# A change to a kernel

A Trainium2 kernel in raw Bass. Each change is traced through the code before it is run; then its result is given, and at the end why.

## The inputs

From the reference program:

~~~python
kernel_name = 'mk_flamingo_gated_d1_seqx_r4_45ef9e'
~~~

The reference program's inputs, by name, type and shape:

~~~text
x: float32 [4, 512, 512]
ctx_1024: float32 [4, 512, 256]
g_xattn: float32 [1]
g_ffn: float32 [1]
L0_xattn_in_proj_w: float32 [512, 256]
L0_xattn_conv_w: float32 [512, 1, 4]
L0_xattn_conv_b: float32 [512]
L0_xattn_x_proj_w: float32 [48, 512]
L0_xattn_dt_proj_w: float32 [512, 16]
L0_xattn_dt_proj_b: float32 [512]
L0_xattn_A_log: float32 [512, 16]
L0_xattn_D: float32 [512]
L0_ffn_w1: float32 [2048, 512]
L0_ffn_w2: float32 [2048, 512]
L0_ffn_w3: float32 [512, 2048]
~~~

## The kernel

This version passes the check below. Parts that the changes do not touch are left out, as marked.

~~~python
from contextlib import ExitStack
import concourse.bass as bass
from concourse import mybir
from concourse.alu_op_type import AluOpType as ALU
ACT = mybir.ActivationFunctionType
AX = mybir.AxisListType
F32 = mybir.dt.float32
BF16 = mybir.dt.bfloat16
F8 = mybir.dt.float8e4
F16 = mybir.dt.float16
P = 128
NB, L, DM = 4, 512, 512
DC = 256
NS, RANK = 16, 16
NE = DM // P
KC = DC // P
FF = 2048
KF = FF // P
NCH = FF // 512
TAPS = 4
WCOLS = DM * FF // P
GN = 2
STEPS = NS // GN
PER = NE * STEPS
ALL = NB * PER
NH = 6
LEAD = 4
MAGIC = 12582912.0
# ... lines 29 to 34 stand in the diff
NW = 3 * WCOLS // WC
SPLIT = (2, 3)
HALF = L // 2
END = 13
SLOTS = ALL - LEAD + 1
TILE = (38, 44, 50, 56, 70, 76, 82, 88, 94, 100, 106, 112, 118, 124, 130, 136)
def tile_slot(i):
    return TILE[i]
# ... lines 43 to 47 left out
class Line:
# ... lines 49 to 51 left out
    def did(self, ins, mark=None):
        ins.then_inc(self.sem, self.step)
        self.n += self.step
        if mark is not None:
            self.at[mark] = self.n
    def now(self):
        return self.sem, self.n
    def of(self, mark):
        return self.sem, self.at[mark] if self.known else self.at.get(mark, self.step)
def build(nc, book, x, ctx_t, in_w, xp_w, dt_w, weights, consts, out):
    u_dram = nc.dram_tensor("u_scratch", [NB, P, NE, L], F32).ap()
    xd_dram = nc.dram_tensor("xd_scratch", [NB, ROWS, L], F32).ap()
    with ExitStack() as ctx:
        def sb(name, shape, dt=F32):
            return ctx.enter_context(nc.sbuf_tensor(name, shape, dt))
# ... lines 67 to 70 left out
        def loads(name):
            return Line(sem("d_" + name), book, name, 16)
        wqa = sb("wq", [P, 12288])
        bb, cc = sb("bb", [P, NS, L]), sb("cc", [P, NS, L])
        hh = [sb(f"hh{i}", [P, GN, L]) for i in range(NH)]
        pair_a = sb("pair", [P, 6, L])
        xin, gbuf = sb("xin", [P, NE, L]), sb("gbuf", [P, NE, L])
        stage_a = sb("stage", [P, WC])
        room = sb("room", [P, 6912])
        cst = sb("cst", [P, 96])
        ident, ones = sb("ident", [P, P]), sb("ones", [P, P])
        diag_d = sb("diag_d", [P, NE, P])
# ... lines 83 to 88 stand in the diff
        def view(of, at, *shape):
            n = 1
            for m in shape:
                n *= m
            v = of[:, at:at + n]
            if len(shape) == 2:
                v = v.rearrange("p (a b) -> p a b", a=shape[0])
            if len(shape) == 3:
                v = v.rearrange("p (a b c) -> p a b c", a=shape[0], b=shape[1])
            return v
        wq = wqa[:, 0:3 * WCOLS // 4].bitcast(F8).rearrange("p (a b) -> p a b", a=3)
        u_s = view(wqa, 4096, NE, L)
        xd, xdt = view(wqa, 8192, 512), view(wqa, 8704, 512)
        xpad0 = [view(wqa, 4096 + 516 * e, 516) for e in range(NE)]
        acc0 = [view(stage_a, 512 * e, 512) for e in range(NE)]
        dt2, u2, du2 = [[pair_a[:, 2 * i, :], pair_a[:, 2 * i + 1, :],
                         view(wqa, 9216 + 1024 * i, L), view(wqa, 9728 + 1024 * i, L)] for i in range(3)]
        spare = view(hh[NH - 2].rearrange("p a b -> p (a b)"), 0, 512)
        pick = view(hh[NH - 1].rearrange("p a b -> p (a b)"), 0, NB, P)
        ctx_sb = [view(room, 0, KC, L), view(wqa, 7168, KC, L)]
        ipw = view(room, 1024, KC, DM)
        diag_w = view(room, 2048, NE, TAPS, P)
        xpad = [view(room, 4096 + 516 * i, 516) for i in range(2)]
        vbuf = [view(room, 5128 + 512 * i, 512) for i in range(2)]
        x2 = [view(room, 0, NE, L), view(stage_a, 0, NE, L)]
# ... lines 114 to 121 stand in the diff
                 view(room, 2048, WC), view(room, 4096, WC), view(wqa, 3 * WCOLS // 4, WC)]
        cw = cst[:, 0:16].rearrange("p (e k) -> p e k", e=NE)
        cb, dskip = cst[:, 16:20], cst[:, 24:28]
        a_neg = cst[:, 28:92].rearrange("p (e n) -> p e n", e=NE)
# ... lines 126 to 134 left out
        wsum, wtot, wmean, winv = small(NW), small(3), small(3), small(3)
# ... lines 136 to 145 left out
        d_const, d_in, d_x = loads("consts"), loads("in"), loads("x")
        d_w = [loads("in_w_first"), loads("in_w_rest")]
        d_ctx0 = [loads("ctx_first"), loads("ctx_second")]
        d_ctx = [loads("ctx_even"), loads("ctx_odd")]
        d_u = [loads("u_even"), loads("u_odd")]
        d_stage = [loads(f"stage{i}") for i in range(6)]
        d_bw, d_dt = loads("bw"), loads("dt_rows")
# ... lines 153 to 158 stand in the diff
        FV, FA, FP = line("front_vector"), line("front_scalar"), line("front_tensor")
        GV, GA, GP = line("softplus_vector"), line("softplus_scalar"), line("dt_proj_tensor")
        HA = line("state_scalar")
        CV = line("vector_products")
        BV, BP = line("first_products"), line("first_rows_of_b")
        ZV, ZA, ZG, ZP = line("z_vector"), line("z_scalar"), line("z_pool"), line("z_tensor")
        WV, WA, WP = line("weight_vector"), line("weight_scalar"), line("weight_tensor")
        YV, YA = line("y_vector"), line("y_scalar")
        MV, MA, MP, MG = line("mlp_vector"), line("mlp_scalar"), line("mlp_tensor"), line("mlp_pool")
        hl = sb("hl", [P, NE, NS])
        heads = sb("heads", [P, GN])
        zero4 = sb("zero4", [P, 4])
# ... lines 171 to 185 left out
        def in_proj(pe, b, e, bank):
            for k in range(KC):
                if b == 0 and e == 0:
                    pe.wait_ge(*d_ctx0[k].of("all"))
                mm = pe.matmul(bank[:, :], ipw[:, k, e * P:(e + 1) * P], ctx_sb[b % 2][:, k, :],
                               start=(k == 0), stop=(k == KC - 1))
            FP.did(mm, ("in", b, e))
        def x_proj(pe, b, e):
            pe.wait_ge(*(FV if b else FA).of(("u", b, e)))
            if b > 1 and e == 0:
                pe.wait_ge(*FA.of(("xd", b - 1)))
                if b == NB - 1:
                    pe.wait_ge(*WV.of("mean"))
            elif b and e == 0:
                pe.wait_ge(*GV.of(("du", NE - 1)))
            mm = pe.matmul(bank_t[0:ROWS, :], xpw[:, e, :], u_at(b, e), start=(e == 0), stop=(e == NE - 1))
            if e == NE - 1:
                FP.did(mm, ("xp", b))
        def dt_bank(g):
            return (bank_a, bank_b, bank_a, bank_t)[g] if g < NE else (bank_a, bank_b)[g % 2]
        def dt_proj(pe, g):
# ... lines 207 to 230 left out
            if b in SPLIT:
                h, p = g // 2 % 2, g % 2
                for j in range(2):
                    q = 2 * p + j
                    mm = pe.matmul(dt_bank(g)[:, HALF * j:HALF * (j + 1)], dtw[:, q * P:(q + 1) * P],
                                   rows[:, HALF * h:HALF * (h + 1)], start=True, stop=True)
            else:
                q = g % NE
                mm = pe.matmul(dt_bank(g)[:, :], dtw[:, q * P:(q + 1) * P], rows[:, :],
# ... lines 240 to 247 left out
        def conv_tensor(pe, b, e):
            pe.wait_ge(*FA.of(("ev", b, e)))
            if b == 1 and e == 0:
                pe.wait_ge(*PV.of("diag_w"))
                pe.wait_ge(*GV.of(("du", 1)))
            for k in range(TAPS):
                mm = pe.matmul(conv_bank(e)[:, :], diag_w[:, e, k, :], xpad[e % 2][:, k:k + L],
# ... lines 255 to 278 left out
        def spread_tensor(pe, n):
            if n == 0:
                pe.wait_ge(*PV.of("pick"))
# ... lines 282 to 294 left out
        def first_front_scalar(act):
            for e in range(NE):
                act.wait_ge(*FP.of(("in", 0, e)))
                if e == 0:
                    act.wait_ge(*PV.of("half"))
# ... lines 300 to 369 left out
        def variance_scalar(act):
            act.wait_ge(*ZV.of("rows"))
            act.wait_ge(*PV.of("consts"))
            ZA.did(act.activation(rstd_h, xmv[:, :, 1], ACT.Identity, bias=eps), "var")
        def z_scales(act, b):
# ... lines 375 to 381 left out
            act.wait_ge(*ZA.now())
# ... lines 383 to 386 left out
        def z_turn_slot(i):
            b, q = i // NE, i % NE
            return z_slot(i) + (1 if b == 0 else 2)
        def z_turned_by(i):
            return i - NE if i < NE * (NB - 1) else i - NE + 1
        def z_turned_in(i):
            return i + NE if i < 2 * NE else i + NE - 1 if 2 * NE < i < 3 * NE + 1 else None
# ... lines 394 to 402 left out
        def z_scalar(act, i):
# ... lines 404 to 416 left out
            act.wait_ge(*ZA.of(("scales", b)))
# ... lines 418 to 422 left out
        def z_vector(v, i):
            v.wait_ge(*ZA.of(("z", i)))
            ZV.did(v.scalar_tensor_tensor(out=z_at(i), in0=(bank_a if i >= NE else bank_b)[:, :], scalar=1.0,
                                          in1=z_at(i), op0=ALU.add, op1=ALU.mult), ("zz", i))
        def z_turn_tensor(pe, i):
# ... lines 428 to 431 left out
            elif b == 0:
                pe.wait_ge(*YV.of(("p", i - 1)))
            else:
                pe.wait_ge(*MA.of(("xqT", z_turned_by(i))))
            for c in range(NE):
                mm = pe.transpose(bank_t[:, c * P:(c + 1) * P], z_at(i)[:, c * P:(c + 1) * P], ident[:, :])
            ZP.did(mm, ("zt", i))
        def z_turn_scalar(act, i):
            act.wait_ge(*ZP.of(("zt", i)))
            if i == NE:
                act.wait_ge(*WV.of("gx"))
            ZA.did(act.activation(gbuf[:, i % NE, :], bank_t[:, :], ACT.Identity, scale=gx_h), ("gT", i))
        def columns(of, q):
# ... lines 445 to 450 left out
        def y_first(v, g):
            v.wait_ge(*ZP.of(("zt", g)))
            v.wait_ge(*YA.of(("y", g)))
            YV.did(v.scalar_tensor_tensor(out=bank_t[:, :], in0=bank_t[:, :], scalar=gx_h, in1=gbuf[:, g, :],
                                          op0=ALU.mult, op1=ALU.mult))
            v.wait_ge(*YV.now())
            YV.did(v.tensor_tensor(columns(x2[0], g), by_rows(bank_t[:, :]), columns(xin, g), ALU.add), ("p", g))
        def gate(v, g):
            b, q = g // NE, g % NE
            v.wait_ge(s_sum, STEPS * (g + 1))
            v.wait_ge(*ZA.of(("gT", g)))
            YV.did(v.tensor_tensor(bank_y[:, :], bank_y[:, :], gbuf[:, q, :], ALU.mult))
            if b in SPLIT:
# ... lines 464 to 467 left out
                v.wait_ge(*YV.now())
                to, rows = [of[:, 2 * h:2 * h + 2, 2 * p * P:2 * (p + 1) * P].rearrange("p c (j d) -> p j c d", j=2)
                            for of in (x2[b % 2], xin)]
                YV.did(v.tensor_tensor(to, bank_y[:, :].rearrange("p (j c d) -> p j c d", j=2, c=2), rows, ALU.add),
                       ("y", g))
                return
            if g == NE:
                v.wait_ge(*WA.of(("sign", NW - 1)))
            v.wait_ge(*YV.now())
            YV.did(v.tensor_tensor(columns(x2[b % 2], q), by_rows(bank_y[:, :]), columns(xin, q), ALU.add), ("y", g))
        def x_done(i):
            b = i // NE
            if b == 0:
                return YV.of(("p", NE - 1))
            return YV.of(("y", NE * b + (1 if b in SPLIT and i % NE < 2 else NE - 1)))
# ... lines 483 to 494 left out
        def weight_sum(act, i):
            s = stage[sum_stage(i)]
            act.wait_ge(*d_stage[sum_stage(i)].of(("sum", i)))
            WA.did(act.activation(s, s, ACT.Abs, accum_out=wsum[:, i:i + 1]), ("sum", i))
        def weight_sum_vector(v, i):
            v.wait_ge(*d_stage[sum_stage(i)].of(("sum", i)))
            WV.did(v.tensor_reduce(wsum[:, i:i + 1], stage[sum_stage(i)], AX.X, ALU.add, apply_absolute_value=True),
                   ("sum", i))
        def weight_total(pe):
            pe.wait_ge(*WA.of(("sum", NW - 2)))
# ... lines 505 to 510 stand in the diff
            v.wait_ge(*WV.now())
            for m in range(3):
# ... lines 513 to 518 stand in the diff
            WV.did(v.tensor_scalar(m1, wmean[:, 0:1], 1e-5 / 127.0, None, ALU.mult))
            WV.did(v.tensor_scalar(m2, wmean[:, 1:2], 1e-5 / 127.0, None, ALU.mult))
            WV.did(v.tensor_scalar(m12h, wmean[:, 0:1], wmean[:, 1:2], 0.5e-10 / (127.0 * 127.0), ALU.mult, ALU.mult))
            WV.did(v.tensor_scalar(g3d, wmean[:, 2:3], gates[:, 1:2], 1.0 / 127.0, ALU.mult, ALU.mult))
            v.wait_ge(*WV.now())
        def weight_round(v, i, k):
# ... lines 525 to 527 left out
            WV.did(v.scalar_tensor_tensor(out=s, in0=s, scalar=winv[:, i // 4:i // 4 + 1],
# ... lines 529 to 532 left out
        def weight_round_scalar(act, i):
            s = stage[round_stage(i)]
            act.wait_ge(*d_stage[round_stage(i)].of(("round", i)))
            act.wait_ge(*WV.of("gx"))
            WA.did(act.activation(s, s, ACT.Identity, bias=magic, scale=winv[:, i // 4:i // 4 + 1]), ("round", i))
        def weight_sign(act, i):
            act.wait_ge(*(WA if rounded_by_scalar(i) else WV).of(("round", i)))
            if i == 4:
                act.wait_ge(*WA.of(("sign", 3)))
# ... lines 542 to 545 left out
            WA.did(act.activation(wq[:, i // 4, c * WC:(c + 1) * WC], stage[round_stage(i)], ACT.Sign, bias=nmagic,
                                 saturate=False),
                   ("sign", i))
# ... lines 549 to 572 left out
        def exp(act, k, parts=(0, 1)):
            b, q, s = where(k)
            g = k // STEPS
            if 0 in parts:
                if k < 2:
                    act.wait_ge(*PV.of("zeros"))
# ... lines 579 to 582 left out
                else:
                    act.wait_ge(s_scan, k - 1)
                if k == 0:
                    act.wait_ge(*PV.of("a_neg"))
# ... lines 587 to 606 left out
        def keep_state(act, k):
            if split(k) and where_split(k)[1] == 0:
# ... lines 609 to 611 left out
                else:
                    act.wait_ge(s_scan, k + 1)
                state = flat(dbank[k % 2] if c_by_vector(k) else hh[k % NH])
                HA.did(act.activation(hl[:, q, n:n + 4], quarters(state)[:, :, HALF - 1], ACT.Copy), k)
        def scan(v, k):
# ... lines 617 to 631 left out
            ins.then_inc(s_scan, 1)
# ... lines 633 to 638 left out
        def times_c_vector(v, k):
            b, q, s = where(k)
            v.wait_ge(s_scan, k + 1)
# ... lines 642 to 654 left out
        def times_c(g_, k):
            b, q, s = where(k)
            g_.wait_ge(s_scan, k + 1)
# ... lines 658 to 673 left out
        def sums(pe, k):
            b, q, s = where(k)
            g = k // STEPS
            if s == 0:
                if g > NE:
                    pe.wait_ge(*YV.of(("y", g - 1)))
                elif g:
                    pe.wait_ge(*YA.of(("y", g - 1)))
                else:
                    pe.wait_ge(*PV.of("diag_d"))
# ... lines 684 to 688 left out
                for c in range(NE):
                    d = 2 * (q % 2) + c // 2 if split(k) else q
                    mm = pe.matmul(bank_y[:, c * P:(c + 1) * P], u2[g % 4][:, c * P:(c + 1) * P], diag_d[:, d, :],
                                   start=(c == 0), stop=False, skip_group_check=True)
                mm.then_inc(s_seed, 1)
# ... lines 694 to 699 left out
            for j in range(2 * NE // parts):
                for c in range(parts):
                    at = (j * parts + c) * P
                    mm = pe.matmul(bank_y[:, (first + c) * P:(first + c + 1) * P], flat(hh[k % NH])[:, at:at + P],
                                   ident[:, :], start=False, stop=(s == STEPS - 1 and at == 7 * P),
                                   is_transpose=True, skip_group_check=True)
            mm.then_inc(s_sum, 1)
        w1q = wq[:, 0, :].rearrange("p (k n) -> p k n", k=NE)
        w2q = wq[:, 1, :].rearrange("p (k n) -> p k n", k=NE)
        w3q = wq[:, 2, :].rearrange("p (k n) -> p k n", k=KF)
        def at_end(i):
            return i >= END
        def bank_ab(i, c):
            return (dbank[0][:, 0, :], dbank[0][:, 1, :]) if at_end(i) and c % 2 else (bank_a, bank_b)
        LAST = NB * NE - 1
        def half_words(bank):
            return bank[:, :].bitcast(F16)
        def bank_x(i):
            return bank_y if i > END else bank_t
        def bank_h(i, r):
            if i == LAST:
                return (bank_t, bank_y, dbank[1][:, 0, :], dbank[0][:, 0, :])[r]
            return dbank[1][:, 0, :] if i >= END - 1 and r else bank_t
        def h16_at(i, half):
            return h_at(i)[:, 2 * half, :].bitcast(F16)
        def hq_part(i, r):
            n = 4 if i == LAST else 8
            return n, (h_at(i)[:, r, 0:256].bitcast(F16) if i == LAST else h16_at(i, r))
        def bank_g(i):
            return dbank[1][:, 1, :] if i >= END - 1 else bank_t
        def h_at(i):
            return hbuf[i % 2]
        def turned(i):
            return tile_slot(i) + 8
        def x2_at(i):
            return x2[i // NE % 2][:, i % NE, :]
        def stats_vector(v, i):
            t = i % NE
            v.wait_ge(*x_done(i))
            MV.did(v.bn_stats(st6[:, t, :], x2_at(i)), ("st", i))
        def aggr_vector(v, i):
# ... lines 741 to 746 stand in the diff
            if i == 0:
                act.wait_ge(*PV.of("consts"))
            MA.did(act.activation(v1[:, t:t + n], mv[:, t:t + n, 1], ACT.Identity, bias=tiny, scale=1e-10 * (1.0 + 1e-6)),
                   ("v1", i))
            MA.did(act.activation(nm[:, t:t + n], mv[:, t:t + n, 0], ACT.Copy, scale=-1.0))
            act.wait_ge(*x_done(i))
# ... lines 753 to 756 left out
        def cfac_pool(g_, i, n):
            t = i % NE
            g_.wait_ge(*MA.of(("v1", i)))
            MG.did(g_.tensor_tensor(cfac[:, t:t + n], v1[:, t:t + n], nhalf[:, 0:n], ALU.pow), ("cfac", i))
        def rows_vector(v, i, n):
# ... lines 762 to 766 left out
            v.wait_ge(*MG.of(("cfac", i)))
# ... lines 768 to 774 left out
        def rows_scalar(act, i, n):
            c = slice(i % NE, i % NE + n)
            act.wait_ge(*MV.of(("amx", i + n - 1)))
            if i == 0:
                act.wait_ge(*WV.of("gx"))
            if at_end(i):
                MA.did(act.activation(sah[:, c], amx[:, c], ACT.Copy, scale=m1), ("sah", i))
                MA.did(act.activation(kk[:, c], amx[:, c], ACT.Copy, scale=m2))
            else:
                act.activation(sah[:, c], amx[:, c], ACT.Copy, scale=m1h)
                MA.did(act.activation(asq[:, c], amx[:, c], ACT.Square), ("sah", i + n - 1))
                act.wait_ge(*MA.now())
                MA.did(act.activation(kk[:, c], asq[:, c], ACT.Copy, scale=m12h))
# ... lines 788 to 795 left out
        def xt_tensor(pe, i):
            pe.wait_ge(*MA.of(("xr", i)))
            if i == END + 1:
                pe.wait_ge(*x_done(i))
# ... lines 800 to 807 stand in the diff
                pe.wait_ge(*ZA.of(("gT", z_turned_in(i - 1))))
            else:
                pe.wait_ge(*MV.of(("out", i - 2)))
            for k in range(NE):
                mm = pe.transpose(half_words(bank_x(i))[:, k * P:(k + 1) * P], xr16[:, k * P:(k + 1) * P], ident16[:, :])
            MP.did(mm, ("xT", i))
        def xqt_scalar(act, i):
            act.wait_ge(*MP.of(("xT", i)))
            MA.did(act.activation(xqT[i % 2].rearrange("p a b -> p (a b)"), half_words(bank_x(i))[:, 0:512], ACT.Identity,
                                  bias=nmagic16), ("xqT", i))
        def chunk_before(i, c):
            if i == END and c == 1:
                return (-1, 0)
            if at_end(i):
                return (i, c - 2) if c >= 2 else (i - 1, c + 2) if i > END else (i - 1, NCH - 1)
            return (i, c - 1) if c else (i - 1, NCH - 1)
        def a_tensor(pe, i, c):
            a, before = bank_ab(i, c)[0], chunk_before(i, c)
            if c == 0:
                pe.wait_ge(*MA.of(("xqT", i)))
                if i == 0:
                    pe.wait_ge(*WA.of(("sign", 7)))
                if z_turned_in(i) is not None:
                    pe.wait_ge(*ZV.of(("zz", z_turned_in(i))))
                if i <= END and pair_before(i) is not None:
                    pe.wait_ge(*GV.of(("du", 2 * pair_before(i) + 1)))
            if i == END and c == 1:
                pe.wait_ge(s_scan, ALL - 1)
            if before[0] >= 0 and at_end(before[0]):
                pe.wait_ge(*MA.of(("th", *before)))
            elif before[0] >= 0:
                pe.wait_ge(*MV.of(("g", *before)))
            for k in range(NE):
                mm = pe.matmul(a[:, :], xqT[i % 2][:, k, :], w1q[:, k, c * 512:(c + 1) * 512],
                               start=(k == 0), stop=(k == NE - 1))
            MP.did(mm, ("a", i, c))
        def b_tensor(pe, i, c):
# ... lines 845 to 847 left out
            for k in range(NE):
                mm = pe.matmul(b_[:, :], xqT[i % 2][:, k, :], w2q[:, k, c * 512:(c + 1) * 512],
                               start=(k == 0), stop=(k == NE - 1))
            MP.did(mm, ("b", i, c))
# ... lines 852 to 854 left out
        def tanh_scalar(act, i, c):
            act.wait_ge(*MP.of(("a", i, c)))
            if at_end(i if c >= 2 else i - 1):
# ... lines 858 to 860 left out
        def gated_vector(v, i, c):
# ... lines 862 to 867 left out
            v.wait_ge(*MP.of(("b", i, c)))
            if i == 0 and c == 0:
                v.wait_ge(*WA.of(("sign", 10)))
# ... lines 871 to 885 left out
        def square_end(act, i, c):
# ... lines 887 to 889 left out
            else:
                act.wait_ge(s_sum, ALL - LEAD)
# ... lines 892 to 903 left out
        def v2_at(i):
            return ssv[:, 2:3] if at_end(i) else ssv[:, 1:2]
        def scales_vector(v, i, part):
            t = i % NE
            if part == 0:
                v.wait_ge(*MV.of(("peak", i, NCH - 1 if at_end(i) else 1)))
                if at_end(i):
# ... lines 911 to 915 left out
            if part == 1:
                v.wait_ge(*MG.of(("rh", i)))
# ... lines 918 to 924 left out
        def hq_scalar(act, i, half):
# ... lines 926 to 928 left out
            MA.did(act.activation(h16_at(i, half), h, ACT.Identity, bias=magic16, scale=csh), ("hq", i, half))
        def rh_pool(g_, i):
            g_.wait_ge(*MA.of(("v2", i)))
            MG.did(g_.tensor_tensor(rh, v2_at(i), nhalf[:, 0:1], ALU.pow), ("rh", i))
        def hq_pool(g_, i, half):
# ... lines 934 to 936 left out
            MG.did(g_.tensor_scalar(h16_at(i, half), h, csh, MAGIC16, ALU.mult, ALU.add), ("hq", i, half))
        def hq_last(eng, line, i, c):
            eng.wait_ge(*MV.of(("csh", i)))
            h, to = h_at(i)[:, c, :], hq_part(i, c)[1]
            if c < 2:
# ... lines 942 to 947 stand in the diff
                if r == 0:
                    pe.wait_ge(*turned_by(i - 1, 0).of(("hqT", i - 1, 0)))
                elif r == 1:
                    pe.wait_ge(*MA.of(("xqT", i)))
                elif r == 2:
                    pe.wait_ge(*turned_by(i - 1, 1).of(("hqT", i - 1, 1)))
# ... lines 954 to 973 stand in the diff
            for j in range(n):
                mm = pe.transpose(half_words(bank_h(i, r))[:, j * P:(j + 1) * P], rows[:, j * P:(j + 1) * P], ident16[:, :])
            MP.did(mm, ("hT", i, r))
        def turned_by(i, r):
            return MV if (i, r) in ((END - 1, 1), (LAST - 1, 1), (LAST, 2), (LAST, 3)) else MA
        def hqt_part(i, r):
            n = hq_part(i, r)[0]
            return (hqT[:, n * r:n * (r + 1), :].rearrange("p a b -> p (a b)"),
                    half_words(bank_h(i, r))[:, 0:n * P])
        def hqt_scalar(act, i, r):
            act.wait_ge(*MP.of(("hT", i, r)))
            if r == 0 and i:
                act.wait_ge(*MP.of(("o", i - 1)))
            to, rows = hqt_part(i, r)
            MA.did(act.activation(to, rows, ACT.Identity, bias=nmagic16), ("hqT", i, r))
        def hqt_vector(v, i, r):
            v.wait_ge(*MP.of(("hT", i, r)))
            v.wait_ge(*MP.of(("o", i - 1)))
# ... lines 992 to 1010 stand in the diff
            t = i % NE
            v.wait_ge(*MP.of(("o", i)))
            MV.did(v.scalar_tensor_tensor(out=x2_at(i), in0=bank_g(i)[:, :], scalar=fin[i % 2], in1=x2_at(i),
# ... lines 1014 to 1019 left out
        with nc.Block() as block:
            @block.sync
            def _(sp):
# ... lines 1023 to 1097 left out
                for k in range(SLOTS):
# ... lines 1099 to 1111 left out
                    for i in range(NW):
                        if k == ((4, 5, 7)[i] if i < 3 else sum_slot(i - 3) + 1):
                            if i < 3:
                                sp.wait_ge(*ZV.of(("rows", 4 * i + 7)))
                            elif (i - 3) % 2:
                                sp.wait_ge(*WV.of(("sum", i - 3)))
                            else:
                                sp.wait_ge(*WA.of(("sum", i - 3)))
                            load_stage(sum_stage(i), weight_part(i), ("sum", i))
                        before = place_before(i)
                        if k == (sum_slot(11 - i) + 1 if i < 2 else FRONT[NB - 1] + 6 if i == 4 else FRONT[NB - 1] + 1 + i if 5 < i < 8
                                 else sign_slot(before) + 1):
                            if i == 0:
                                sp.wait_ge(*WV.of(("sum", NW - 1)))
                            elif i == 1:
                                sp.wait_ge(*WA.of(("sum", NW - 2)))
                            elif i == 4:
                                sp.wait_ge(*FP.of(("in", NB - 1, NE - 1)))
                            elif i == 6:
                                sp.wait_ge(*FP.of(("conv", NB - 1, NE - 1)))
                            elif i == 7:
                                sp.wait_ge(*FV.of(("u", NB - 1, NE - 1)))
                            else:
                                sp.wait_ge(*WA.of(("sign", before)))
                            load_stage(round_stage(i), weight_part(i), ("round", i))
                    for b in range(1, NB):
                        for s in range(STEPS):
                            if k == last_use(b - 1, s) - LEAD + 1:
                                load_bb(b, s)
                            if k == last_use(b - 1, s) + 1:
                                load_cc(b, s)
                        if k == PER * b + 1:
# ... lines 1144 to 1149 stand in the diff
                    store_out(i)
                for t in range(NE):
                    sp.wait_ge(*d_out[t].of(NE * (NB - 1) + t))
            @block.gpsimd
            def _(g_):
# ... lines 1155 to 1165 left out
                PG.did(g_.memset(ones[:, :], 1.0), "ones")
                for k in range(2, LEAD):
                    times_b(g_, k)
                for k in range(0, 38):
# ... lines 1170 to 1172 left out
                    if k < ALL and not c_by_vector(k):
                        times_c(g_, k)
                    if k + LEAD < ALL:
                        times_b(g_, k + LEAD)
                    if k == 10:
                        g_.wait_ge(*ZA.of("var"))
                        g_.wait_ge(*PV.of("consts"))
                        ZG.did(g_.tensor_tensor(rstd, rstd_h, nhalf, ALU.pow), "rstd")
                for k in range(38, 80):
                    if k < ALL and not c_by_vector(k):
# ... lines 1183 to 1186 left out
                    if k + LEAD < ALL:
# ... lines 1188 to 1191 left out
                for k in range(80, SLOTS):
# ... lines 1193 to 1195 left out
                    if k < ALL and not c_by_vector(k):
# ... lines 1197 to 1216 left out
                hq_last(g_, MG, 15, 2)
                hq_last(g_, MG, 15, 3)
            @block.scalar
            def _(act):
# ... lines 1221 to 1235 left out
                for k in range(0, 38):
                    if k + LEAD - 2 < ALL:
                        keep_state(act, k + LEAD - 2)
                    for i in range(NW):
                        if k == round_slot(i) and rounded_by_scalar(i):
                            weight_round_scalar(act, i)
                    if k + LEAD < ALL:
# ... lines 1243 to 1252 left out
                    for i in range(NW):
# ... lines 1254 to 1256 left out
                        if k == FRONT[b] + 9:
                            x_dbl_scalar(act, b)
                    for n in PAIR:
# ... lines 1260 to 1265 stand in the diff
                    for b in range(NB):
                        if k == (13, 34, 66, 94)[b]:
                            z_scales(act, b)
# ... lines 1269 to 1279 left out
                    for i in range(0, NW, 2):
                        if k == sum_slot(i):
                            weight_sum(act, i)
                for k in range(38, 80):
                    for i in range(END):
                        c = k - tile_slot(i) - 1
                        if 0 <= c < NCH:
# ... lines 1287 to 1300 stand in the diff
                    for i in range(END + 1):
                        if k == tile_slot(i) - 2:
                            xr_scalar(act, i)
# ... lines 1304 to 1317 left out
                    for i in TILES:
                        if i >= NE and k == z_turn_slot(i):
# ... lines 1320 to 1331 left out
                for k in range(80, SLOTS):
# ... lines 1333 to 1339 left out
                    if k + LEAD < ALL:
                        exp(act, k + LEAD)
                    if k + LEAD - 2 < ALL:
# ... lines 1343 to 1348 left out
                            dt_scalar(act, 2 * n)
                            dt_scalar(act, 2 * n + 1)
                    for i in range(END):
# ... lines 1352 to 1363 stand in the diff
                            if first + n > END:
                                rows_scalar(act, END, 1)
                    for i in range(END):
# ... lines 1367 to 1374 left out
                    for i in TILES:
                        if i >= NE and k == z_turn_slot(i):
# ... lines 1377 to 1384 left out
                hqt_scalar(act, 12, 0)
# ... lines 1386 to 1397 left out
                hqt_scalar(act, 13, 0)
# ... lines 1399 to 1402 left out
                hqt_scalar(act, 13, 1)
# ... lines 1404 to 1411 left out
                hqt_scalar(act, 14, 0)
# ... lines 1413 to 1417 left out
                hqt_scalar(act, 15, 0)
                hqt_scalar(act, 15, 1)
            @block.tensor
            def _(pe):
                pe.wait_ge(*PV.of("spare"))
# ... lines 1423 to 1442 left out
                for k in range(0, 38):
# ... lines 1444 to 1446 left out
                    if 0 <= k - 1 < ALL:
# ... lines 1448 to 1451 left out
                            dt_proj(pe, 2 * n + 1)
                    for b in (1, 2, 3):
                        front_tensor(pe, b, k)
# ... lines 1455 to 1460 stand in the diff
                for k in range(38, 80):
                    if 0 <= k - 1 < ALL:
                        sums(pe, k - 1)
                    for i in range(END + 1):
# ... lines 1465 to 1481 stand in the diff
                            dt_proj(pe, 2 * n + 1)
                    for i in range(END + 1):
                        c = k - tile_slot(i)
# ... lines 1485 to 1493 left out
                for k in range(80, SLOTS):
                    if 0 <= k - 1 < ALL:
                        sums(pe, k - 1)
                    for n in PAIR:
# ... lines 1498 to 1509 stand in the diff
                    for i in range(END + 1):
                        if k == tile_slot(i) - 1:
                            xt_tensor(pe, i)
                    for i in TILES:
                        if k == z_turn_slot(i):
# ... lines 1515 to 1531 left out
                ht_tensor(pe, 12, 0)
                ab_tensor(pe, 13, 2)
                ab_tensor(pe, 13, 3)
                ht_tensor(pe, 12, 1)
# ... lines 1536 to 1540 left out
                ht_tensor(pe, 13, 0)
                ab_tensor(pe, 14, 2)
                xt_tensor(pe, 15)
                ht_tensor(pe, 13, 1)
# ... lines 1545 to 1549 left out
                ht_tensor(pe, 14, 0)
                ab_tensor(pe, 15, 3)
                ht_tensor(pe, 14, 1)
                out_tensor(pe, 14)
                ht_tensor(pe, 15, 2)
                ht_tensor(pe, 15, 0)
                ht_tensor(pe, 15, 1)
                ht_tensor(pe, 15, 3)
                out_tensor(pe, 15, (0, 2, 1, 3))
            @block.vector
            def _(v):
                PV.did(v.memset(spare[:, :], 0.5), "spare")
                v.memset(magic, MAGIC)
                v.memset(nmagic, -MAGIC)
                v.memset(magic16, MAGIC16)
                v.memset(nmagic16, -MAGIC16)
# ... lines 1566 to 1568 left out
                PV.did(v.memset(nhalf, -0.5), "consts")
# ... lines 1570 to 1572 left out
                for bank in dbank:
                    v.memset(bank[:, 0, 0:1], MAGIC)
                    PV.did(v.memset(bank[:, 1, 0:1], 0.0), "zeros")
                v.wait_ge(*d_const.of("all"))
                PV.did(v.tensor_scalar(cst[:, 0:20], cst[:, 0:20], 0.5, None, ALU.mult), "half")
# ... lines 1578 to 1583 stand in the diff
                v.wait_ge(*PV.now())
                for e in (0, 1):
                    for j in range(TAPS):
                        PV.did(v.tensor_scalar(diag_w[:, e, j, :], ident[:, :], cw[:, e, j:j + 1], None, ALU.mult),
                               "diag_w")
                first_front_vector(v)
                for n in range(2 * GN):
                    at = RANK + n
                    PV.did(v.tensor_copy(pick[:, n, :], ident[:, at:at + 1].to_broadcast([P, P])), "pick")
                for e in (2, 3):
                    for j in range(TAPS):
                        PV.did(v.tensor_scalar(diag_w[:, e, j, :], ident[:, :], cw[:, e, j:j + 1], None, ALU.mult),
# ... lines 1596 to 1604 left out
                for k in range(0, 38):
                    if k + LEAD - 1 < ALL:
                        scan(v, k + LEAD - 1)
                    if k + LEAD - 1 < ALL and c_by_vector(k + LEAD - 1):
# ... lines 1609 to 1620 left out
                    for i in range(NW):
                        if k == round_slot(i) and not rounded_by_scalar(i):
                            weight_round(v, i, k + LEAD)
                    for i in range(NE):
                        if k == z_turn_slot(i):
# ... lines 1626 to 1801 left out
~~~

## The check

Each version is built for the chip and then run in the instruction-level simulator with its race detector on. The run must end, and the outputs must be finite and agree with the reference within bounds. A version can fail by a data race, a semaphore race, a deadlock, NaN or inf, wrong values, a read of memory that it has not written, or a refusal by the build. The simulator fills memory that was never written with NaN and refuses most reads of bytes that still belong to an earlier tile.

## Change 1, to the kernel above

~~~diff
--- before.py
+++ after.py
@@ -29,6 +29,7 @@
 MAGIC16 = 1536.0
 FRONT = {1: -1, 2: 8, 3: 17}
 TOTAL = 19
+SUMS = 36
 PAIR = {2: 25, 3: 37, 4: 49, 5: 64, 6: 87, 7: 99}
 ROWS = RANK + 2 * NS
 WC = 2048
@@ -83,6 +84,7 @@
         dtw, xpw = sb("dtw", [P, DM]), sb("xpw", [P, NE, ROWS])
         sm = sb("sm", [P, 282])
         ident16 = sb("ident16", [P, P], F16)
+        ones16 = sb("ones16", [P, 1], F16)
         dbank = [ctx.enter_context(nc.psum_tensor(f"da{i}", [P, GN, L], F32)) for i in range(2)]
         bank_y, bank_a, bank_b, bank_t = [ctx.enter_context(nc.psum_tensor(f"bank_{n}", [P, 512], F32))
                                           for n in "yabt"]
@@ -114,8 +116,11 @@
         hbuf = [view(room, 2048, NCH, 512), view(wqa, 3 * WCOLS // 4, NCH, 512)]
         th = [view(room, 4096 + 512 * i, 512) for i in range(2)]
         hqT = view(room, 5120, 1024).bitcast(BF16).rearrange("p (a b) -> p a b", a=KF)
+        hqT16 = view(room, 5120, 1024).bitcast(F16).rearrange("p (a b) -> p a b", a=KF)
         xr = view(room, 6144, 512)
         xr16 = view(room, 6144, 256).bitcast(F16)
+        w3sum = view(room, 6400, 256).bitcast(F16)[0:1, :]
+        offset = ones[0:1, 0:P // 2].bitcast(F16)
         xqT = [view(room, 6656, 256).bitcast(BF16).rearrange("p (a b) -> p a b", a=NE),
                sb("xqT1", [P, NE, P], BF16)[:, :, :]]
         stage = [stage_a[:, :], view(wqa, 0, WC), view(wqa, WC, WC),
@@ -153,6 +158,7 @@
         d_uw = [loads("uw_first"), loads("uw_last")]
         d_bb, d_cc = [loads(f"bb{s}") for s in range(STEPS)], [loads(f"cc{s}") for s in range(STEPS)]
         d_out = [loads(f"out{t}") for t in range(NE)]
+        d_turn = [loads("turned_h_first"), loads("turned_h_second")]
         s_m1, s_exp, s_scan, s_m2, s_sum, s_seed = (
             sem("s_m1"), sem("s_exp"), sem("s_scan"), sem("s_m2"), sem("s_sum"), sem("s_seed"))
         PV, PA, PG = line("prep_vector"), line("prep_scalar"), line("prep_pool")
@@ -505,6 +511,16 @@
             pe.wait_ge(*WV.of(("sum", NW - 1)))
             pe.wait_ge(*FA.of(("xd", NB - 2)))
             WP.did(pe.matmul(bank_t[:, 0:NW], ones[:, :], wsum, start=True, stop=True), "total")
+        def column_sums(pe):
+            pe.wait_ge(*WA.of(("sign", NW - 1)))
+            pe.wait_ge(*YV.of(("p", NE - 1)))
+            pe.wait_ge(*PV.of("ident16"))
+            for f in range(KF):
+                mm = pe.matmul(bank_t[0:1, :], ones16[:, :], w3q[:, f, :], start=(f == 0), stop=(f == KF - 1))
+            WP.did(mm, "columns")
+        def column_sums_scalar(act):
+            act.wait_ge(*WP.of("columns"))
+            WA.did(act.activation(w3sum, bank_t[0:1, :], ACT.Copy), "columns")
         def weight_mean(v):
             v.wait_ge(*WP.of("total"))
             WV.did(v.reduce_sum(wtot, bank_t[:, 0:NW].rearrange("p (a b) -> p a b", a=3), AX.X), "mean")
@@ -513,6 +529,7 @@
                 WV.did(v.tensor_scalar(wmean[:, m:m + 1], wtot[:, m:m + 1], 1.0 / (DM * FF), 1e-5, ALU.mult, ALU.max))
             v.wait_ge(*WV.now())
             WV.did(v.reciprocal(winv, wmean))
+            WV.did(v.memset(offset, -MAGIC16), "offset")
             v.wait_ge(*PA.of("gates"))
             WV.did(v.tensor_scalar(gx_h, gates[:, 0:1], 0.5, None, ALU.mult), "gx")
             WV.did(v.tensor_scalar(m1h, wmean[:, 0:1], 0.5e-5 / 127.0, None, ALU.mult))
@@ -741,6 +758,8 @@
             t = i % NE
             v.wait_ge(*MV.of(("st", i)))
             MV.did(v.bn_aggr(mv[:, t, :], st6[:, t, :]), ("mv", i))
+        def by_dma(i):
+            return i < END - 1
         def center_scalar(act, i, n):
             t = i % NE
             act.wait_ge(*MV.of(("mv", i + n - 1)))
@@ -800,8 +819,7 @@
             elif i > END:
                 pe.wait_ge(*MA.of(("xqT", i - 1)))
             elif i == 0:
-                pe.wait_ge(*x_done(i))
-                pe.wait_ge(*PV.of("ident16"))
+                pe.wait_ge(*WA.of("columns"))
             elif i == NE:
                 pe.wait_ge(*MV.of(("out", i - 1)))
             elif i == 1 or i == NE + 1:
@@ -942,6 +960,12 @@
                 line.did(eng.activation(to, h, ACT.Identity, bias=magic16, scale=csh), ("hq", i, c))
             else:
                 line.did(eng.tensor_scalar(to, h, csh, MAGIC16, ALU.mult, ALU.add), ("hq", i, c))
+        def turn_by_dma(sp, i):
+            for r in range(2):
+                sp.wait_ge(*MA.of(("hq", i, r)))
+                if r == 0 and i:
+                    sp.wait_ge(*MP.of(("o", i - 1)))
+                d_turn[r].did(sp.dma_start_transpose(hqT16[:, 8 * r:8 * r + 8, :], h16_at(i, r)), ("hqT", i, r))
         def ht_tensor(pe, i, r):
             if i == LAST:
                 pe.wait_ge(*(MA if r < 2 else MG).of(("hq", i, r)))
@@ -954,20 +978,11 @@
                 else:
                     pe.wait_ge(*MA.of(("th", i, 3)))
             else:
-                pe.wait_ge(*(MG if at_end(i) or i == END - 1 and r else MA).of(("hq", i, r)))
+                pe.wait_ge(*(MG if at_end(i) or r else MA).of(("hq", i, r)))
                 if i >= END:
                     pe.wait_ge(*turned_by(i - 1, r).of(("hqT", i - 1, r)))
-                elif i == END - 1:
-                    if r:
-                        pe.wait_ge(s_scan, ALL)
-                    else:
-                        pe.wait_ge(*MA.of(("xqT", i + 1)))
                 elif r:
-                    pe.wait_ge(*MA.of(("hqT", i, 0)))
-                elif i == NE - 1:
-                    pe.wait_ge(*MV.of(("out", i - 1)))
-                elif z_turned_in(i + 1) is not None:
-                    pe.wait_ge(*ZA.of(("gT", z_turned_in(i + 1))))
+                    pe.wait_ge(s_scan, ALL)
                 else:
                     pe.wait_ge(*MA.of(("xqT", i + 1)))
             n, rows = hq_part(i, r)
@@ -992,19 +1007,24 @@
             to, rows = hqt_part(i, r)
             MV.did(v.tensor_scalar(to, rows, -MAGIC16, None, ALU.add), ("hqT", i, r))
         def out_tensor(pe, i, groups=range(NCH)):
-            if i == 0:
-                pe.wait_ge(*WA.of(("sign", NW - 1)))
             if i >= END and 0 in groups:
                 pe.wait_ge(*MV.of(("out", i - 1)))
-            if i < END - 1:
-                pe.wait_ge(*MA.of(("hqT", i, 1)))
+            if by_dma(i) and 0 in groups:
+                pe.wait_ge(*ZA.of(("gT", max(j for j in range(NE, 4 * NE) if z_turn_slot(j) < turned(i) + 2))))
+                if tile_slot(i + 1) - 1 < turned(i) + 2:
+                    pe.wait_ge(*MA.of(("xqT", i + 1)))
+                pe.wait_ge(*WV.of("offset"))
+                pe.matmul(bank_g(i)[:, :], offset, w3sum, start=True, stop=False)
             for g in groups:
-                if i == LAST:
+                if by_dma(i):
+                    pe.wait_ge(*d_turn[g // 2].of(("hqT", i, g // 2)))
+                elif i == LAST:
                     pe.wait_ge(*turned_by(i, g).of(("hqT", i, g)))
-                elif i >= END - 1 and g % 2 == 0:
+                elif g % 2 == 0:
                     pe.wait_ge(*turned_by(i, g // 2).of(("hqT", i, g // 2)))
                 for f in range(4 * g, 4 * g + 4):
-                    mm = pe.matmul(bank_g(i)[:, :], hqT[:, f, :], w3q[:, f, :], start=(f == 0), stop=(f == KF - 1))
+                    mm = pe.matmul(bank_g(i)[:, :], (hqT16 if by_dma(i) else hqT)[:, f, :], w3q[:, f, :],
+                                   start=(f == 0 and not by_dma(i)), stop=(f == KF - 1))
             if g == NCH - 1:
                 MP.did(mm, ("o", i))
         def out_vector(v, i):
@@ -1144,6 +1164,8 @@
                             sp.wait_ge(*x_done(NE * b - 1))
                             d_x.did(sp.dma_start(xin[:, :, :], x_rows(b)), b)
                     for i in range(END - 1):
+                        if k == turned(i):
+                            turn_by_dma(sp, i)
                         if k == turned(i) + 3:
                             store_out(i)
                 for i in range(END - 1, NB * NE):
@@ -1260,6 +1282,8 @@
                         if k == PAIR[n]:
                             dt_scalar(act, 2 * n)
                             dt_scalar(act, 2 * n + 1)
+                    if k == SUMS:
+                        column_sums_scalar(act)
                     for i in range(END + 1):
                         if k == tile_slot(i) - 2:
                             xr_scalar(act, i)
@@ -1287,14 +1311,8 @@
                             tanh_scalar(act, i, c)
                     if k + LEAD - 2 < ALL:
                         keep_state(act, k + LEAD - 2)
-                    for i in range(END - 1):
-                        if k == tile_slot(i) + 9:
-                            hqt_scalar(act, i, 1)
                     if k + LEAD < ALL:
                         exp(act, k + LEAD)
-                    for i in range(END - 1):
-                        if k == tile_slot(i) + 8:
-                            hqt_scalar(act, i, 0)
                     for first, n, done in TURNS:
                         if k == done + 3:
                             center_scalar(act, first, n)
@@ -1352,12 +1370,6 @@
                         if k == tile_slot(i) + 7:
                             hq_scalar(act, i, 0)
                             hq_scalar(act, i, 1)
-                    for i in range(END - 1):
-                        if k == tile_slot(i) + 9:
-                            hqt_scalar(act, i, 1)
-                    for i in range(END - 1):
-                        if k == tile_slot(i) + 8:
-                            hqt_scalar(act, i, 0)
                     for first, n, done in TURNS:
                         if k == done + 5:
                             rows_scalar(act, first, min(n, END - first))
@@ -1455,6 +1467,8 @@
                     if k == TOTAL:
                         pe.wait_ge(*PG.of("ones"))
                         weight_total(pe)
+                    if k == SUMS:
+                        column_sums(pe)
                     for i in TILES:
                         if k == z_turn_slot(i):
                             z_turn_tensor(pe, i)
@@ -1465,17 +1479,11 @@
                         if k == tile_slot(i) - 1:
                             xt_tensor(pe, i)
                     for i in range(END - 1):
-                        if k == tile_slot(i) + 9:
-                            ht_tensor(pe, i, 1)
-                    for i in range(END - 1):
                         if k == tile_slot(i) + 10:
                             out_tensor(pe, i, (0, 1))
                     for i in TILES:
                         if k == z_turn_slot(i):
                             z_turn_tensor(pe, i)
-                    for i in range(END - 1):
-                        if k == tile_slot(i) + 8:
-                            ht_tensor(pe, i, 0)
                     for n in PAIR:
                         if k == PAIR[n]:
                             dt_proj(pe, 2 * n)
@@ -1498,12 +1506,6 @@
                         if k == PAIR[n]:
                             dt_proj(pe, 2 * n)
                             dt_proj(pe, 2 * n + 1)
-                    for i in range(END - 1):
-                        if k == tile_slot(i) + 9:
-                            ht_tensor(pe, i, 1)
-                    for i in range(END - 1):
-                        if k == tile_slot(i) + 8:
-                            ht_tensor(pe, i, 0)
                     for i in range(END - 1):
                         if k == tile_slot(i) + 10:
                             out_tensor(pe, i, (0, 1))
@@ -1578,6 +1580,7 @@
                 v.wait_ge(*PA.of("a"))
                 PV.did(v.tensor_scalar(a_neg, a_neg, -1.0, None, ALU.mult), "a_neg")
                 v.wait_ge(*PG.of("ident"))
+                v.memset(ones16[:, :], 1.0)
                 PV.did(v.tensor_copy(ident16[:, :], ident[:, :]), "ident16")
                 for e in range(NE):
                     PV.did(v.tensor_scalar(diag_d[:, e, :], ident[:, :], dskip[:, e:e + 1], None, ALU.mult), "diag_d")
~~~

### Trace

1. Diff in order.
   - `SUMS = 36`: a new slot.
   - `ones16` [128,1] F16 and views `hqT16`, `w3sum` (row 0 of room words 6400..6655) and `offset` (row 0 of `ones`, 128 F16).
   - `d_turn`: two DMA lines.
   - `column_sums` and its scalar copy: use `bank_t`.
   - `weight_mean`: gains the memset of `offset`.
   - `by_dma`: true for tiles 0..11.
   - `xt_tensor(0)`: waits for "columns" instead of `x_done` and `ident16`.
   - `turn_by_dma`: added on sync at `turned(i)`.
   - `ht_tensor`: keeps only the branches for tiles 12 and up.
   - `out_tensor`: seeds with `offset` × `w3sum` and reads `hqT16`.
   - Calls of `hqt_scalar` and `ht_tensor` for tiles 0..11 go.
   - `ones16` memset: added before `ident16`.

2. Arithmetic. `hq` holds 1536 + q in F16 with |q| at most 127. Between 1024 and 2048 the F16 spacing is 1, so q is exact. The product with w3 sums to Σq·w + 1536·Σw. The seed is (-1536)·Σw. Σw runs over 16·128 = 2048 signs, so |Σw| ≤ 2048, exact in F16. Partial sums reach about 1663·2048 = 3.4 million, below 2^24, so fp32 is exact. The result equals the old one, where scalar added `nmagic16`.

3. Seed matmul shape. `offset` is [1,128] and `w3sum` is [1,512], both from partition 0. Output is 128 × 512 fp32, one bank. `start=True` clears and overwrites the whole bank; the 16 later matmuls carry `start=(f == 0 and not by_dma(i))`, false, and accumulate. `column_sums` gives a [1,512] output from a one-column F16 stationary and F8 moving operand; the replaced product already mixed a 16-bit stationary operand with this F8 one.

4. Who writes `offset`? It overlays `ones`. Pool writes `ones`, PE waits for `PG.of("ones")` and reads it in `weight_total`, and `weight_mean` starts with `v.wait_ge(*WP.of("total"))`. So memset follows the read. PE waits for `WV.of("offset")` before the seed. No other printed line reads `ones`. WV gets one increment more, and marks are taken from the running count, so later waits shift with it.

5. Who writes `ones16`? The memset has no increment, but `PV.did(v.tensor_copy(ident16...` follows on the same queue, which is strict FIFO by the Trainium skill, and `column_sums` waits for "ident16". The earlier constants are published the same way.

6. `w3sum` bytes. Room 6400..6655 lies after `xr16` (6144..6399), `vbuf` (to 6151), `hqT` (to 6143), and before `xqT[0]` (6656). It overlaps the full-width `xr` (6144..6655). Does anything still write `xr`? `xt_tensor` reads `xr16` only; `xr_scalar` and the body of `center_scalar` are left out. An F32 write there would destroy row 0 of the sums. This stays open; F16 rounding through `xr16` needs no F32 copy.

7. Slot 36 on PE and scalar. PE waits for sign 11, `("p",3)` and `ident16`; scalar then waits for "columns". There is a deadlock if sign 11 comes after `column_sums_scalar` on scalar. `sign_slot` is left out. `gated_vector(0,0)` needs sign 10 and `gate` at g = 4 needs sign 11, so signs end around this point. For `("p",3)`: `xr_scalar(0)` is issued at scalar slot 36, right after, and depends on tile 0's row maximum, hence on `x_done(0)`. The z turns of batch 0 must thus come no later than about there. Slot 37 for sign 11 would hang; nothing printed says that.

8. `bank_t` around slot 36. `column_sums` follows `("p",3)`, the last vector use. `xt_tensor(0)` waits for the scalar copy by `WA.of("columns")`; that carries `p` too, and `ident16` was awaited earlier on PE.

9. Seed into `bank_t`, tile 0 (slot 38, out at 48): it waits for the last `gT` turned before slot 48, and since 44-1 = 43 < 48 also for `xqT(1)`. Tile 7 (82, out at 92): 88-1 = 87 < 92, so `xqT(8)`. For tile 8, `z_turned_in(8)` is None; it has no z read of its own. Tile 11 (112, out 122): `xqT(12)` and the last z turn. In these cases `xt(i+1)` has itself waited for `out(i-1)` directly or in order.

10. Tile 3 (56, out 66): tile 4's xt is at 69, so no `xqT` wait, and the removed branch for `i == NE - 1` carried `MV.of(("out", i - 1))`. Can the seed overwrite `bank_t` before `out_vector(2)` reads it? z turn 7 comes after `xqT(3)`, perhaps before out(2) at 60, so `gT` need not cover it. But PE slot 65 issues `sums(64)`, g = 8, s = 0, with `pe.wait_ge(*YV.of(("y", g - 1)))`, that is y(7). `gate(7)` needs `s_sum` 64, from `sums(63)` at PE slot 64, while tile 2's store is at sync slot 61. Vector issues `out_vector(2)` before `gate(7)` if it keeps near its store slot; its call is left out. Vector is FIFO, so that wait orders the read before the seed at 66.

11. The transpose DMA. Source: [128,1024] F16 of `hbuf`, 2-byte, 128 partitions; destination [128,8,128] in SBUF; issued from sync. The Trainium skill requires HWDGE, SBUF destination, 2-byte dtype and a partition count multiple of 16; all hold. Column block j must land in `hqT16[:, 8r+j, :]`; that is the natural split of [1024,128]. Both streams are sync's own, so the warning about two transposing streams does not bite.

12. Its ordering. Read: waits for `hq(i,0)`, then `hq(i,1)`, each from scalar. Write: `MP.of(("o", i - 1))` at r = 0 covers both halves on the same sync program. PE waits for `d_turn[g // 2]`. The next DMA on a line is issued only after `o(i)`, which waited for the last, so one transfer per semaphore is in flight.

13. Reuse of `hbuf` by tile i+2. PE no longer reads it, but vector's own `out_vector(i)` waits for `o(i)`, which waited for both DMAs, and tile i+2's gating comes after it (slot +12 against about +11). Whether the hidden lines of `gated_vector` name a removed mark is not shown. Tile 12's `hqt_scalar` waits for `o(11)`, hence for the last DMA.

14. Does sync stall its loads into a cycle? At slot 46 it waits for scalar slot 45 work; loads of slots up to 45 are already issued, and `o(i-1)` is four slots back. No cycle. `ht_tensor(12,·)` keeps MA for r = 0 and MG for r = 1, `xqT(13)` and `s_scan` ALL, as before.

15. Weighing: no printed line yields a certain fault. Possible ones, in order met: a hang at slot 36 if sign 11 is later, corruption of `w3sum` if `xr` is live, and a layout surprise in the transpose. The riskiest access is the seed of tile 3 into `bank_t`, closed by `pe.wait_ge(*YV.of(("y", g - 1)))`. The forecast is a pass.

Verdict before the run: it passes the check (chance of passing: 72 in 100).

### Result

The version passed the check. It also gave the right result on a Trainium2 chip.

## Why change 1 passed

A near version failed with a semaphore race:

~~~text
SemaphoreRace: PE (I-3361) waits for semaphore $141 d_turned_h >= 16, which can be met by SP (I-213) (incremented it to 16) and also by SP (I-215) (incremented it to 32): on hardware the wait may pass after either.
~~~

From that version to this one:

~~~diff
--- before.py
+++ after.py
@@ -159,5 +159,5 @@
         d_bb, d_cc = [loads(f"bb{s}") for s in range(STEPS)], [loads(f"cc{s}") for s in range(STEPS)]
         d_out = [loads(f"out{t}") for t in range(NE)]
-        d_turn = loads("turned_h")
+        d_turn = [loads("turned_h_first"), loads("turned_h_second")]
         s_m1, s_exp, s_scan, s_m2, s_sum, s_seed = (
             sem("s_m1"), sem("s_exp"), sem("s_scan"), sem("s_m2"), sem("s_sum"), sem("s_seed"))
@@ -966,5 +966,5 @@
                 if r == 0 and i:
                     sp.wait_ge(*MP.of(("o", i - 1)))
-                d_turn.did(sp.dma_start_transpose(hqT16[:, 8 * r:8 * r + 8, :], h16_at(i, r)), ("hqT", i, r))
+                d_turn[r].did(sp.dma_start_transpose(hqT16[:, 8 * r:8 * r + 8, :], h16_at(i, r)), ("hqT", i, r))
         def ht_tensor(pe, i, r):
             if i == LAST:
@@ -1018,5 +1018,5 @@
             for g in groups:
                 if by_dma(i):
-                    pe.wait_ge(*d_turn.of(("hqT", i, g // 2)))
+                    pe.wait_ge(*d_turn[g // 2].of(("hqT", i, g // 2)))
                 elif i == LAST:
                     pe.wait_ge(*turned_by(i, g).of(("hqT", i, g)))
~~~

The easiest place to break is the pair of transposes that `turn_by_dma` issues for one tile. Between them sync waits only for `("hq", i, 1)`, so both can be in flight together. PE wants each half on its own: `pe.wait_ge(*d_turn[g // 2].of(("hqT", i, g // 2)))`.

In the near version both halves raised `d_turned_h`. PE's wait for 16 could be met by SP I-213 (to 16) or by SP I-215 (to 32); these are likely tile 0's two halves, whose marks are the line's first two. The message decides that case. The Trainium skill's DMA page gives the chip's reason: engines finish independently, so another transfer's early completions can fill the count, and each in-flight slot needs its own semaphore.

`d_turn = [loads("turned_h_first"), loads("turned_h_second")]` with `d_turn[r].did(...)` provides that. Within one line, tile i+1's transfer is issued after `sp.wait_ge(*MP.of(("o", i - 1)))`, taken for tile i+1, hence after `o(i)`. `o(i)` follows PE's waits on both lines. So each semaphore has one transfer in flight, and tile i's target, 16(i+1), up to 192 for tile 11, has one meaning. The same wait keeps the DMA from overwriting `hqT` while PE reads it.

The trace in hindsight. Step 12 decided it: "one transfer per semaphore is in flight" is exactly what the near version lacked.

Step 9, "Tile 7 (82, out at 92)", is false: 82 is tile 6. Tile 7 is at 88, out at 98, and xt(8) is at 93, so the `xqT(8)` wait still applies.

Step 14, "`o(i-1)` is four slots back", is false for tile 4: `turned(4)` is 78 and out of tile 3 starts at 66, 12 slots earlier. In step 13, "slot +12" likewise fails for tiles 2 and 3, where tile i+2 starts 20 slots later (50 to 70, 56 to 76); the order it argues still holds.

Steps 6, 7, 10, 11 and 13 rested partly on left-out lines or a guess (`xr` writes, `sign_slot`, the `out_vector` call, block layout, `gated_vector`). The pass settles for this schedule that slot 36 does not hang, that `w3sum` survives and that the layout is right.

To carry over. When a PE turn is replaced by DMAs whose halves are awaited separately, check that no two transfers in flight raise the same semaphore, and find the wait that holds back the next transfer on each.
